# A change to a kernel

A Trainium2 kernel in raw Bass. Each change is traced through the code before it is run; then its result is given, and at the end why.

## The inputs

From the reference program:

~~~python
kernel_name = 'mk_decoder_preln_d2_seqx_r8_54b733'
~~~

The reference program's inputs, by name, type and shape:

~~~text
x: float32 [64, 64, 128]
ctx_1024: float32 [64, 64, 128]
mask_1x1xSxS2_bk0: bool [1, 1, 64, 64]
L0_attn_w_dw: float32 [128, 3]
L0_attn_w_pw: float32 [128, 128]
L0_attn_w_qkv: float32 [384, 128]
L0_attn_w_o: float32 [128, 128]
L0_attn_w_gate: float32 [128, 128]
L0_attn_b_gate: float32 [128]
L0_attn_ln_g: float32 [128]
L0_attn_ln_b: float32 [128]
L0_attn_w_moe_gate: float32 [4, 128]
L0_attn_w1: float32 [4, 512, 128]
L0_attn_b1: float32 [4, 512]
L0_attn_w2: float32 [4, 128, 512]
L0_attn_b2: float32 [4, 128]
L0_xattn_g1: float32 [128]
L0_xattn_b1: float32 [128]
L0_xattn_g2: float32 [128]
L0_xattn_b2: float32 [128]
L0_xattn_Wq: float32 [128, 1024]
L0_xattn_Wkv: float32 [128, 2048]
L0_xattn_Wout: float32 [1024, 128]
L0_ffn_router_w: float32 [8, 128]
L0_ffn_rg: float32 [8, 128, 512]
L0_ffn_ru: float32 [8, 128, 512]
L0_ffn_rd: float32 [8, 512, 128]
L0_ffn_sg: float32 [128, 1024]
L0_ffn_su: float32 [128, 1024]
L0_ffn_sd: float32 [1024, 128]
L1_attn_Wq: float32 [128, 128]
L1_attn_bq: float32 [128]
L1_attn_Wk: float32 [128, 128]
L1_attn_bk: float32 [128]
L1_attn_Wv: float32 [128, 128]
L1_attn_bv: float32 [128]
L1_attn_Wo: float32 [128, 128]
L1_attn_bo: float32 [128]
L1_xattn_Wq: float32 [128, 1024]
L1_xattn_Wk: float32 [128, 1024]
L1_xattn_Wv: float32 [128, 1024]
L1_xattn_Wo: float32 [1024, 128]
L1_xattn_rel_bias: float32 [16, 32]
L1_ffn_router_w: float32 [8, 128]
L1_ffn_router_b: float32 [8]
L1_ffn_expert_w: float32 [8, 128, 128]
L1_ffn_expert_b: float32 [8, 128]
~~~

## The kernel

This version passes the check below. Parts that the changes do not touch are left out, as marked.

~~~python
from contextlib import ExitStack
import concourse.bass as bass
from concourse import mybir
import numpy as np
F32 = mybir.dt.float32
U32 = mybir.dt.uint32
U8 = mybir.dt.uint8
ALU = mybir.AluOpType
ACT = mybir.ActivationFunctionType
AX = mybir.AxisListType
P = 128
D = 128
SEQ = 64
NSEQ = 64
TOKENS = NSEQ * SEQ
TILES = TOKENS // P
# ... lines 17 to 21 left out
HP = H // 2
# ... lines 23 to 45 left out
def over(ap, axis, count):
    shape = list(ap.shape)
    return ap.unsqueeze(axis).broadcast_to(shape[:axis] + [count] + shape[axis:])
# ... lines 49 to 59 left out
        self.rstd = sem(name + "_rstd")
        self.normed = sem(name + "_normed")
def step_of(g, d):
    return g, d
def count(step, per, extra):
    g, d = step
    return per * g + (per * d + extra)
def reach(engine, sem, value):
    if not isinstance(value, int) or value > 0:
        engine.wait_ge(sem, value)
# ... lines 70 to 81 left out
def later(step, n):
    return step_of(step[0], step[1] + n)
def norm_stats(dve, m, step, src, sem, count_of_norms, before, tiles=2):
# ... lines 85 to 93 left out
def norm_root(pool, m, step, sem, count_of_norms, before, tiles=2):
    pool.wait_ge(sem.var, count(step, count_of_norms, before + 1))
    pool.tensor_tensor(m.rstd[:, 0:tiles], m.var_eps[:, 0:tiles], m.minus_half[:, 0:tiles], ALU.pow).then_inc(sem.rstd, 1)
def norm_apply(dve, m, step, src, dst, sem, count_of_norms, before, tiles=2):
    dve.wait_ge(sem.rstd, count(step, count_of_norms, before + 1))
    for t in range(tiles):
        dve.tensor_scalar(dst(t), src(t), m.mean_var[:, t, 0:1], m.rstd[:, t:t + 1],
                          ALU.subtract, ALU.mult).then_inc(sem.normed, 1)
def linear_attention(nc, m):
# ... lines 103 to 110 left out
    with ExitStack() as ctx:
        def sb(name, shape):
            return ctx.enter_context(nc.sbuf_tensor("la_" + name, shape, F32))
        def sem(name):
            return stage_semaphore(nc, m, "la_" + name)
        xn = sb("xn", [P, GT, D])
# ... lines 117 to 138 left out
        top = sb("top", [P, GT])
# ... lines 140 to 148 left out
        ln = NormSemaphores(sem, "ln")
# ... lines 150 to 172 left out
        scores_done = sem("scores_done")
# ... lines 174 to 205 left out
        with nc.Block() as block:
# ... lines 207 to 222 left out
            def _(pe):
# ... lines 224 to 253 left out
                def score(a, rd):
                    if a is None:
                        return
                    if rd == 0:
                        pe.wait_ge(kpar_ready, count(a, 2, 2))
                    else:
                        pe.wait_ge(scores_ready, count(a, ROUNDS, rd))
                    pe.wait_ge(qpairs_ready, count(a, ROUNDS, rd + 1))
                    for b in range(2):
                        for r in range(2):
                            rows = slice(HALF * r, HALF * r + HALF)
                            mm = pe.matmul(SCORES[r][:, HL * SEQ * b:HL * SEQ * (b + 1)],
                                           kpar[rows, 2 * rd + b].rearrange("p a n -> p (a n)"),
                                           qpairs[rows, rd % 2, b].rearrange("p i q -> p (i q)"), start=True, stop=True)
                    mm.then_inc(scores_done, 1)
# ... lines 269 to 363 left out
            def _(act):
# ... lines 365 to 368 left out
                def activate(e, which):
                    if e is None:
                        return
                    for n in which:
# ... lines 373 to 377 left out
                        act.activation(hid[:, n // F0 % 2, n % F0, :], HIDDEN[n % 2], ACT.Silu,
                                       bias=w["b1"][:, n:n + 1]).then_inc(hid_ready, 1)
# ... lines 380 to 447 left out
            def _(dve):
                dve.wait_ge(m.loaded_x, 16)
                def row(step):
                    return lambda t: m.X[:, bass.ds(count(step, GT, t), 1), :]
# ... lines 452 to 461 left out
                def body(a, e, nxt):
# ... lines 463 to 504 left out
                    else:
# ... lines 506 to 510 left out
                        for rd in range(ROUNDS):
# ... lines 512 to 514 left out
                            dve.tensor_tensor(scores[:, rd % 2].rearrange("p r b i q -> p (r b i) q"), SCORE_PAIR,
                                              over(w["causal_kq"][:], 1, 2 * HP), ALU.mult).then_inc(scores_ready, 1)
# ... lines 517 to 528 left out
                        dve.tensor_tensor(attnT[:], FIRST, rden[:], ALU.mult).then_inc(attn_ready, 1)
                        dve.wait_ge(gate_ready, count(a, 1, 1))
                        dve.wait_ge(out_done, count(a, 1, 1))
                        dve.scalar_tensor_tensor(out=gate[:], in0=gate[:], scalar=1.0, in1=THIRD,
                                                 op0=ALU.add, op1=ALU.mult).then_inc(gated, 1)
                        dve.wait_ge(gated, count(a, 1, 1))
                        dve.scalar_tensor_tensor(out=x2T[:], in0=gate[:], scalar=0.5, in1=x1T[:],
                                                 op0=ALU.mult, op1=ALU.add).then_inc(x2T_ready, 1)
# ... lines 537 to 547 left out
                    if a is not None:
# ... lines 549 to 554 left out
                        dve.tensor_tensor(gw[:], lg, over(top[:], 2, E0), ALU.subtract).then_inc(gw_step, 1)
# ... lines 556 to 559 left out
                dve.tensor_scalar(half_gate[:], w["b_gate"][:], 0.5, None, ALU.mult).then_inc(half_ready, 1)
                run_groups(dve, body)
                dve.wait_ge(b2_added, GROUPS)
def latent_attention(nc, m):
    w = m.w
    STEPS = TILES // 2
    SB = 2 * P // SEQ
    NS = 2 * P
    KEYS = 2 * SEQ
    UNITS = 8
    UP = HP // 2
    PROJ = HP
    FOLDS = 4
    NORMS = 3
    LEAD = 2
    LAG = 2
    with ExitStack() as ctx:
        def sb(name, shape):
            return ctx.enter_context(nc.sbuf_tensor("xa_" + name, shape, F32))
# ... lines 579 to 585 left out
        xn = sb("xn", [P, 2, D])
# ... lines 587 to 590 left out
        probs = sb("probs", [P, 4, UP, KEYS])
        probsT = sb("probsT", [P, 2, UP * P])
        top = sb("top", [P, 4, UP])
# ... lines 594 to 597 left out
        ln = NormSemaphores(sem, "ln")
# ... lines 599 to 609 left out
        scores_done = sem("scores_done")
# ... lines 611 to 616 left out
        probs_turned = sem("probs_turned")
# ... lines 618 to 627 left out
        def exists(step):
            return not isinstance(step[0], int) or step[0] + step[1] >= 0
# ... lines 630 to 634 left out
        with nc.Block() as block:
            @block.tensor
            def _(pe):
# ... lines 638 to 646 left out
                def turn_inputs(step):
                    pe.wait_ge(ln.normed, count(step, 2 * NORMS, 2 * NORMS))
# ... lines 649 to 667 left out
                def score(step, k, u):
                    seq, half = unit(u)
                    pe.wait_ge(q_ready, count(step, PROJ, UP * half + UP))
                    for n in range(UP):
                        head = 2 * (UP * half + n)
                        mm = pe.matmul(bank(u % 2)[:, KEYS * n:KEYS * n + KEYS],
                                       qT[:, k, seq, head:head + 2, :].rearrange("p a q -> p (a q)"),
                                       kvT[:, k, seq, :], start=True, stop=True)
                    mm.then_inc(scores_done, 1)
                def turn(step, u):
# ... lines 678 to 681 left out
                    mm.then_inc(probs_turned, 1)
# ... lines 683 to 696 left out
                def turn_share(share):
                    pe.wait_ge(lns.normed, count(share, 2, 2))
# ... lines 699 to 738 left out
            def _(act):
                act.wait_ge(m.loaded_latent, m.loaded_latent_all)
                def inputs(step, k):
                    act.wait_ge(kv_turned, count(step, 1, 1))
                    for n in range(2):
                        act.activation(kvT[:, k, :, SEQ * n:SEQ * n + SEQ],
                                       seqs_of(bank(IN_BANK)[:, NS * n:NS * n + NS]), ACT.Identity,
                                       bias=w["x_affine"][:, 2 * n + 1:2 * n + 2], scale=w["x_affine"][:, 2 * n:2 * n + 1])\
# ... lines 747 to 759 left out
                def body(step, k, ahead):
                    share = later(step, -LAG)
                    for s in range(UNITS if ahead >= 0 else 4):
# ... lines 763 to 765 left out
                        if here and s >= 2 or before and s < 2:
                            u = s - 2
                            act.wait_ge(probs_turned, count(step, UNITS, u + 1))
# ... lines 769 to 799 left out
            def _(pool):
# ... lines 801 to 807 left out
                def body(step, k, ahead):
                    for s in range(UNITS if ahead >= 0 else 1):
                        if s >= 1 or not is_first(step):
                            u = s - 1
                            pool.wait_ge(inverse_ready, count(step, UNITS, u + 1))
                            pool.tensor_tensor(probs[:, u % 4], probs[:, u % 4], over(total[:, u % 4], 2, KEYS),
                                               ALU.mult).then_inc(probs_ready, 1)
# ... lines 815 to 827 left out
                pool.wait_ge(share_kept, 2 * STEPS)
            @block.vector
            def _(dve):
                dve.wait_ge(m.loaded_ctx, 16)
                def normed_share(share, part):
# ... lines 833 to 838 left out
                    else:
# ... lines 840 to 843 left out
                        dve.tensor_copy(m.share_var[:, at], m.mean_var[:, 0:2, 1]).then_inc(noted, 1)
                        dve.tensor_copy(m.share_rstd[:, at], m.rstd[:, 0:2]).then_inc(noted, 1)
                def normed(step, part):
                    def row(x):
                        return lambda t: x[:, bass.ds(count(step, 2, t), 1), :]
                    if part == 1:
                        reach(dve, kv_turned, count(step, 1, 0))
                        norm_apply(dve, m, step, row(m.C), lambda t: cn[:, t, :], ln, NORMS, 0)
                    if part == 2:
                        norm_apply(dve, m, step, row(m.X), lambda t: xn[:, t, :], ln, NORMS, 1)
                    if part == 4:
                        norm_apply(dve, m, step, lambda t: xn[:, t, :], lambda t: lat[:, t, :], ln, NORMS, 2)
                    if part == 0:
                        norm_stats(dve, m, step, row(m.C), ln, NORMS, 0)
                    if part == 1:
                        norm_stats(dve, m, step, row(m.X), ln, NORMS, 1)
                    if part == 3:
                        dve.wait_ge(ln.normed, count(step, 2 * NORMS, 4))
                        norm_stats(dve, m, step, lambda t: xn[:, t, :], ln, NORMS, 2)
                def body(step, k, ahead):
                    for s in range(UNITS if ahead >= 0 else 5):
                        here, before = ahead >= 0, not is_first(step)
                        if here and s >= 1 or before and s < 1:
                            u = s - 1
                            dve.wait_ge(exp_ready, count(step, UNITS, u + 1))
                            dve.tensor_reduce(total[:, u % 4], probs[:, u % 4], AX.X, ALU.add).then_inc(sum_ready, 1)
                            dve.wait_ge(sum_ready, count(step, UNITS, u + 1))
                            dve.reciprocal(total[:, u % 4], total[:, u % 4]).then_inc(inverse_ready, 1)
                        if here:
                            scores = bank(s % 2).rearrange("p (h k) -> p h k", k=KEYS)
                            dve.wait_ge(scores_done, count(step, UNITS, s + 1))
# ... lines 875 to 896 left out
                dve.wait_ge(x_added, STEPS)
                dve.wait_ge(noted, 2 * (STEPS - 1))
# ... lines 899 to 910 left out
def route_and_share(nc, m):
    w = m.w
    T = TILES
    UNITS = FS * GROUPS
# ... lines 915 to 917 left out
    with ExitStack() as ctx:
        def sb(name, shape, dtype=F32):
            return ctx.enter_context(nc.sbuf_tensor("rt_" + name, shape, dtype))
# ... lines 921 to 927 left out
        top = sb("top", [P, T])
# ... lines 929 to 946 left out
        ln = NormSemaphores(sem, "ln")
# ... lines 948 to 964 left out
        with nc.Block() as block:
# ... lines 966 to 974 left out
            def _(pe):
                pe.wait_ge(m.loaded_shared, 32)
                def turn_last():
                    pe.wait_ge(ln.normed, LAST)
# ... lines 979 to 1052 left out
            def _(dve):
# ... lines 1054 to 1058 left out
                def note_last():
                    dve.tensor_copy(m.share_var[:, T - LAST:], m.mean_var[:, 0:LAST, 1]).then_inc(noted, 1)
                    dve.tensor_copy(m.share_rstd[:, T - LAST:], m.rstd[:, 0:LAST]).then_inc(noted, 1)
                def scale_logits(part):
                    if part == 0:
                        dve.wait_ge(noted, 2)
                        dve.tensor_tensor(mean_square[:], m.share_var[:], m.share_rstd[:], ALU.mult).then_inc(routed, 1)
                        done(1)
                        dve.tensor_tensor(mean_square[:], mean_square[:], m.share_rstd[:], ALU.mult).then_inc(routed, 1)
# ... lines 1068 to 1070 left out
                    if part == 2:
                        dve.wait_ge(logits_done, 1)
                        dve.wait_ge(rms_ready, 1)
                        dve.tensor_tensor(prob[:], bank(ROUTE_BANK)[:, 0:E1 * T].rearrange("p (t e) -> p e t", e=E1),
                                          over(inverse_rms[:], 1, E1), ALU.mult).then_inc(routed, 1)
                def softmax(part):
                    if part == 0:
# ... lines 1078 to 1080 left out
                        dve.tensor_tensor(prob[:], prob[:], over(top[:], 1, E1), ALU.subtract).then_inc(routed, 1)
# ... lines 1082 to 1086 left out
                    if part == 2:
                        done(8)
                        dve.tensor_tensor(prob[:], prob[:], over(top[:], 1, E1), ALU.mult).then_inc(routed, 1)
                def pick(part, j, values, made):
# ... lines 1091 to 1093 left out
                    if part == 1:
                        done(made + 1)
                        dve.tensor_tensor(equal[:], values[:], over(ranked[:, j, :], 1, E1), ALU.is_equal).then_inc(routed, 1)
                        done(made + 2)
                        dve.tensor_tensor(equal[:], equal[:], over(w["left_ids"][:], 2, T), ALU.mult).then_inc(routed, 1)
                    if part == 2:
# ... lines 1100 to 1102 left out
                        dve.tensor_tensor(chosen[:, j], equal[:], over(first[:], 1, E1), ALU.is_equal).then_inc(routed, 1)
                def without_first():
                    done(14)
                    dve.scalar_tensor_tensor(out=rest[:], in0=chosen[:, 0], scalar=-2.0, in1=prob[:],
                                             op0=ALU.mult, op1=ALU.add).then_inc(routed, 1)
                def weigh(part):
# ... lines 1109 to 1112 left out
                    if part == 1:
# ... lines 1114 to 1116 left out
                        dve.tensor_tensor(m.pair_weights[:], ranked[:], over(pair_sum[:], 1, 2), ALU.mult).then_inc(routed, 1)
                def place(part):
                    if part == 0:
# ... lines 1120 to 1123 left out
                        dve.tensor_tensor(summed[:], summed[:], counts, ALU.subtract).then_inc(routed, 1)
                    if part == 1:
# ... lines 1126 to 1128 left out
                        dve.tensor_scalar(beyond[:], summed[:], float(CAP), float(4 * SLOTS), ALU.is_ge, ALU.mult).then_inc(routed, 1)
                    if part == 2:
                        dve.tensor_tensor(slot[:], summed[:], over(w["expert_base"][:], 2, T), ALU.add).then_inc(routed, 1)
                        done(29)
                        dve.tensor_tensor(slot[:], slot[:], beyond[:], ALU.add).then_inc(routed, 1)
                    if part == 3:
                        done(30)
                        dve.tensor_tensor(pair_slot[:], chosen[:], over(slot[:], 1, 2), ALU.mult).then_inc(routed, 1)
# ... lines 1137 to 1199 left out
def run_experts(nc, m):
    HALF = CAP // 2
    UNITS = 2 * FR
    w = m.w
    with ExitStack() as ctx:
        def sb(name, shape):
            return ctx.enter_context(nc.sbuf_tensor("ex_" + name, shape, F32))
# ... lines 1207 to 1228 left out
        with nc.Block() as block:
# ... lines 1230 to 1299 left out
            def _(dve):
                def body(e, k, ahead):
                    if ahead < 0:
                        return
                    for n in range(UNITS):
                        f, half = n // 2, n % 2
                        dve.wait_ge(silu_ready, count(e, UNITS, n + 1))
                        dve.tensor_tensor(mid[:, f, HALF * half:HALF * half + HALF], bank(UP_BANK + 2 * (n % 3))[:, 0:HALF],
                                          silu[:, n % 3, :], ALU.mult).then_inc(mid_ready, 1)
# ... lines 1309 to 1311 left out
def biased_buffers(nc, m, ctx):
    b = Shared()
    INNER_TILES = 2
    def sb(name, shape, dtype=F32):
        return ctx.enter_context(nc.sbuf_tensor("ba_" + name, shape, dtype))
    def sem(name):
        return stage_semaphore(nc, m, "ba_" + name)
    b.scaled_mask = sb("scaled_mask", [P, SEQ])
    b.bias = sb("bias", [P, HP, SEQ])
    b.xn = sb("xn", [P, 4, D])
# ... lines 1322 to 1325 left out
    b.ln = NormSemaphores(sem, "ln")
# ... lines 1327 to 1334 left out
def causal_attention(nc, m, biased):
    w = m.w
    STEPS = TILES // 2
    NS = 2 * P
    SB = NS // SEQ
    UNITS = 2
# ... lines 1341 to 1348 left out
    with ExitStack() as ctx:
        def sb(name, shape):
            return ctx.enter_context(nc.sbuf_tensor("ca_" + name, shape, F32))
# ... lines 1352 to 1358 left out
        xn = sb("xn", [P, 2, D])
# ... lines 1360 to 1365 left out
        probs = sb("probs", [P, 2, 2 * HP, SEQ])
        probsT = sb("probsT", [P, 2, 2, J, P])
        top = sb("top", [P, 2, 2 * HP])
# ... lines 1369 to 1375 left out
        ln = NormSemaphores(sem, "ln")
# ... lines 1377 to 1396 left out
        scores_done = sem("scores_done")
# ... lines 1398 to 1400 left out
        probs_turned = sem("probs_turned")
# ... lines 1402 to 1427 left out
        with nc.Block() as block:
            @block.sync
            def _(sp):
# ... lines 1431 to 1435 left out
                for par in range(2):
                    sp.dma_start(m.skewed[par].rearrange("h (r e) -> h r e", e=OFFSETS),
                                 over(by_offset[:, OFFSETS * par:OFFSETS * par + OFFSETS], 1, SEQ)).then_inc(offsets_stored, 16)
# ... lines 1439 to 1445 left out
            def _(pe):
# ... lines 1447 to 1470 left out
                def next_rows():
                    pe.wait_ge(biased.ln.normed, NEXT_NORMS)
# ... lines 1473 to 1475 left out
                def next_queries(n):
                    if n == 0:
                        pe.wait_ge(biased.in_ready, 1)
                    if n == 1:
                        pe.wait_ge(less_top, UNITS * STEPS)
# ... lines 1481 to 1483 left out
                def next_inputs():
                    pe.wait_ge(biased.ln.normed, 2 * NEXT_NORMS)
# ... lines 1486 to 1491 left out
                def turn_rows(step, k):
                    pe.wait_ge(ln.normed, count(step, 2, 2))
# ... lines 1494 to 1517 left out
                def score(step, k, u):
                    for c in range(4):
                        for g in range(QUARTERS):
                            rows = slice(QUARTER * g, QUARTER * g + QUARTER)
                            pe.matmul(bank(g)[QUARTER * c:QUARTER * c + QUARTER, 0:NS], w["ident"][rows, rows],
                                      over(w["causal_bias"][rows, c % 2, :], 1, 2 * QP), start=True, stop=False)
                    for b in range(2):
                        for g in range(QUARTERS):
                            rows = slice(QUARTER * g, QUARTER * g + QUARTER)
                            mm = pe.matmul(bank(g)[:, P * b:P * b + P], qpar[rows, k, 2 * u + b].rearrange("p a q -> p (a q)"),
                                           kpairs[rows, k, 2 * u + b].rearrange("p i n -> p (i n)"), start=False, stop=(b == 1))
                    mm.then_inc(scores_done, 1)
                def turn(step, u, b):
# ... lines 1531 to 1537 left out
                    mm.then_inc(probs_turned, 1)
# ... lines 1539 to 1629 left out
            def _(act):
# ... lines 1631 to 1635 left out
                def copies_q(step, k):
                    act.wait_ge(qk_done, count(step, 1, 1))
                    for par in range(2):
                        act.activation(qpar[:, k, :, par, :], seqs_of(bank(QK_BANK)[:, 0:NS]), ACT.Identity,
                                       bias=qbias[:, par:par + 1], scale=w["parity"][:, par:par + 1]).then_inc(q_ready, 1)
                def copies_k(step, k):
                    for i in range(QP):
                        act.activation(kpairs[:, k, :, i, :], seqs_of(bank(QK_BANK)[:, NS:]), ACT.Identity,
                                       bias=kbias[:, i:i + 1], scale=w["pair_quarter"][:, i:i + 1]).then_inc(kpairs_ready, 1)
# ... lines 1645 to 1652 left out
                def copy_turned(step, u, b):
                    if b == 0:
                        reach(act, attn_done, count(step, UNITS, u - 1))
                    act.wait_ge(probs_turned, count(step, 2 * UNITS, 2 * u + b + 1))
                    act.activation(probsT[:, u, b].rearrange("p j n -> p (j n)"), bank(TURN_BANK), ACT.Copy)\
                        .then_inc(probsT_ready, 1)
                def exp(step, u):
                    act.wait_ge(less_top, count(step, UNITS, u + 1))
                    act.activation(probs[:, u], probs[:, u], ACT.Exp, scale=float(DH0) ** -0.5).then_inc(exp_ready, 1)
# ... lines 1662 to 1703 left out
                act.activation(tiles_of(out_bias[0:1, :]), over(bank(1)[0:1, 0:D], 1, 2), ACT.Copy).then_inc(out_bias_ready, 1)
# ... lines 1705 to 1715 left out
            def _(pool):
# ... lines 1717 to 1724 left out
                def combine(step, k):
                    pool.wait_ge(weight_ready, count(step, 1, 1))
                    pool.wait_ge(gathered[k], count(step, 8 * PAIRS, 8 * PAIRS * (2 - k)))
                    pool.tensor_tensor(got[:, k], got[:, k], over(weight[:, k], 2, D), ALU.mult).then_inc(combined, 1)
# ... lines 1729 to 1752 left out
            def _(dve):
                def row(step):
                    return lambda t: m.X[:, bass.ds(count(step, 2, t), 1), :]
# ... lines 1756 to 1759 left out
                def next_normed(first):
                    reach(dve, biased.in_turned, first)
                    norm_apply(dve, m, step_of(0, first), next_tile(first), lambda t: biased.xn[:, t, :], biased.ln, 1, 0, NEXT_NORMS)
# ... lines 1763 to 1765 left out
                def scale_mask():
# ... lines 1767 to 1769 left out
                    dve.tensor_scalar(hidden[:], mask[:], 1.0, -LOWEST, ALU.subtract, ALU.mult).then_inc(bias_step, 1)
                    dve.tensor_scalar(biased.scaled_mask[:], mask[:], DHX ** -0.5, None, ALU.mult).then_inc(bias_step, 1)
                def mask_bias():
                    dve.wait_ge(bias_loaded, 32)
                    dve.tensor_tensor(biased.bias[:], m.bias_values[:].rearrange("p (h k) -> p h k", h=HP), over(mask[:], 1, HP),
                                      ALU.mult).then_inc(bias_step, 1)
                    dve.wait_ge(bias_step, 4)
                    dve.tensor_tensor(biased.bias[:], biased.bias[:], over(hidden[:], 1, HP), ALU.add).then_inc(biased.bias_ready, 1)
# ... lines 1778 to 1784 left out
                def stats(step):
                    dve.wait_ge(combined, count(step, ADDS, ADDS))
                    norm_stats(dve, m, step, row(step), ln, 1, 0)
                def normed(step):
                    reach(dve, hT_turned, count(step, 1, 0))
                    norm_apply(dve, m, step, row(step), lambda t: xn[:, t, :], ln, 1, 0)
                def softmax(step, u):
                    def by_quarter(ap):
                        return ap.rearrange("p (g n) k -> p g n k", g=QUARTERS)
                    scores = m.ps[:, 0:QUARTERS, 0:NS].rearrange("p g (n k) -> p g n k", k=SEQ)
                    dve.wait_ge(scores_done, count(step, UNITS, u + 1))
                    dve.tensor_reduce(top[:, u].rearrange("p (g n) -> p g n", g=QUARTERS), scores, AX.X, ALU.max).then_inc(top_ready, 1)
                    reach(dve, probs_turned, count(step, 2 * UNITS, 2 * u - 2))
                    dve.wait_ge(top_ready, count(step, UNITS, u + 1))
                    dve.tensor_tensor(by_quarter(probs[:, u]), scores, by_quarter(over(top[:, u], 2, SEQ)), ALU.subtract)\
                        .then_inc(less_top, 1)
                def normalise(step, k):
# ... lines 1802 to 1804 left out
                    dve.tensor_tensor(attnT[:], bank(ATTN_BANK)[:, 0:NS], rden[:], ALU.mult).then_inc(attn_ready, 1)
# ... lines 1806 to 1810 left out
                def body(step, k, ahead):
# ... lines 1812 to 1826 left out
                    if ahead >= 2:
                        normed(later(step, 2))
# ... lines 1829 to 1846 left out
                dve.tensor_scalar(qbias[:], w["parity"][:], w["c_bias"][:, 0:1], None, ALU.mult).then_inc(spread_bias_ready, 1)
                dve.tensor_scalar(kbias[:], w["pair_quarter"][:], w["c_bias"][:, 1:2], None, ALU.mult).then_inc(spread_bias_ready, 1)
                for first in range(2):
# ... lines 1850 to 1852 left out
                    normed(step_of(0, first))
                run_steps(dve, STEPS, body, DEPTH, LEAD)
                dve.wait_ge(x_added, STEPS)
def biased_attention(nc, m, b):
    w = m.w
    STEPS = TILES // 2
    NS = 2 * P
    UNITS = 4
    UH = HP // 2
# ... lines 1862 to 1864 left out
    NORMS = 4
    LEAD = 3
    LAG = 2
    with ExitStack() as ctx:
        def sb(name, shape, dtype=F32):
            return ctx.enter_context(nc.sbuf_tensor("ba_" + name, shape, dtype))
        def sem(name):
            return stage_semaphore(nc, m, "ba_" + name)
        scaled_mask, bias, xn, inT = b.scaled_mask, b.bias, b.xn, b.inT
# ... lines 1874 to 1878 left out
        probs = sb("probs", [P, 4, UH, 2, SEQ])
        probsT = sb("probsT", [P, 2, UH, P])
        top = sb("top", [P, 4, 2 * UH])
        total = sb("total", [P, 4, 2 * UH])
# ... lines 1883 to 1885 left out
        ln, bias_ready, in_turned, in_ready = b.ln, b.bias_ready, b.in_turned, b.in_ready
        proj_done, proj_even, proj_odd = b.proj_done, b.proj_even, b.proj_odd
        rows_ready = sem("rows_ready")
        scores_done = sem("scores_done")
        masked = sem("masked")
        biased = sem("biased")
# ... lines 1892 to 1897 left out
        probs_turned = sem("probs_turned")
# ... lines 1899 to 1919 left out
        def exists(step):
            return not isinstance(step[0], int) or step[0] + step[1] >= 0
        def by_head(u):
            return probs[:, u % 4].rearrange("p h b k -> p (h b) k")
        with nc.Block() as block:
            @block.tensor
            def _(pe):
                pe.wait_ge(m.loaded_biased, 32)
                pe.wait_ge(m.loaded_top, 16)
                def turn_inputs(step):
                    pe.wait_ge(ln.normed, count(step, NORMS, NORMS))
                    pe.wait_ge(rows_ready, count(step, 1, -1))
                    copied(pe, step, -2)
                    for n, src in enumerate((xn, rows)):
# ... lines 1934 to 1953 left out
                def score(k, u):
                    t, half = unit(u)
                    at = slice(SEQ * t, SEQ * t + SEQ)
                    for n in range(UH):
                        for seq in range(2):
                            part = slice(SEQ * seq, SEQ * seq + SEQ)
                            for par in range(2):
                                head = 2 * (UH * half + n) + par
                                mm = pe.matmul(bank(seq)[SEQ * par:SEQ * par + SEQ, SEQ * n:SEQ * n + SEQ],
                                               qT[k][part, head, at], kT[k][part, head, at], start=True, stop=True)
                    mm.then_inc(scores_done, 1)
                def turn(step, u):
                    reach(pe, probs_ready, count(step, UNITS, u + 1))
                    reach(pe, probsT_ready, count(step, UNITS, u))
                    for n in range(UH):
                        mm = pe.transpose(bank(TURN_BANK)[:, P * n:P * n + P],
                                          probs[:, u % 4, n].rearrange("p b k -> p (b k)"), w["ident"][:])
                    mm.then_inc(probs_turned, 1)
                def attend(k, u):
                    t, half = unit(u)
                    for n in range(UH):
                        for par in range(2):
                            head = 2 * (UH * half + n) + par
# ... lines 1977 to 1984 left out
                    reach(pe, attn_ready, count(step, UNITS, u))
                def project(step, t):
                    pe.wait_ge(attn_ready, count(step, UNITS, 2 * t + 2))
                    if t == 0:
                        reach(pe, x_added, count(step, 1, 0))
                    for hp in range(HP):
                        mm = pe.matmul(bank(OUT_BANK)[:, P * t:P * t + P], attnT[:, t, hp, :], w["bo1"][:, hp, :],
# ... lines 1992 to 1998 stand in the diff
                    mm.then_inc(top_turned, 1)
                def top_logits(top):
                    pe.wait_ge(topT_ready, count(top, 1, 1))
                    for t in range(2):
                        mm = pe.matmul(bank(OUT_BANK)[:, NS + E1 * t:NS + E1 * t + E1],
                                       topT[:, t, :], w["router1"][:], start=True, stop=True)
                    mm.then_inc(top_logits_done, 1)
                def body(step, k, ahead):
                    here, before = ahead >= 0, not is_first(step)
                    top = later(step, -LAG)
                    for s in range(UNITS):
                        if ahead >= 1:
                            projection(later(step, 1), PER_SLOT * s)
# ... lines 2012 to 2017 stand in the diff
                            if s == 3 and exists(top):
                                pe.wait_ge(topT_ready, count(top, 1, 1))
                            project(later(step, -1), s // 2)
                        if s == 3 and exists(top):
# ... lines 2022 to 2032 stand in the diff
                            attendable(step, s - 3)
                        if ahead >= 1:
                            projection(later(step, 1), PER_SLOT * s + 2)
                        if s == UNITS - 1 and ahead >= 2:
                            turn_inputs(later(step, 2))
                        if attends:
                            attend(k if s >= 3 else 1 - k, s - 3)
                for n in range(STEPS + 1):
                    body(step_of(0, n), n % 2, min(2, STEPS - 1 - n))
                turn_top(step_of(0, STEPS - 1))
                top_logits(step_of(0, STEPS - 1))
            @block.scalar
            def _(act):
# ... lines 2046 to 2056 left out
                def body(step, k, ahead):
                    here, before = ahead >= 0, not is_first(step)
                    top = later(step, -LAG)
                    for s in range(UNITS):
                        if ahead >= 1:
                            copy(later(step, 1), 1 - k, PER_SLOT * s)
                        if s == 2 and exists(top):
                            top_rows(top)
                        if here and s >= 2 or before and s < 2:
                            u = s - 2
                            act.wait_ge(probs_turned, count(step, UNITS, u + 1))
# ... lines 2068 to 2075 left out
                        if here and s >= 3 or before and s < 3:
# ... lines 2077 to 2081 left out
                            act.activation(attnT[:, t, UH * half:UH * half + UH, :].rearrange("p h (b q) -> p b h q", q=SEQ),
                                           m.ps[:, ATTN_BANK:ATTN_BANK + 2, 0:UH * SEQ].rearrange("p b (h q) -> p b h q", q=SEQ),
                                           ACT.Copy).then_inc(attn_ready, 1)
                        if here:
                            act.wait_ge(less_top, count(step, UNITS, s + 1))
                            act.activation(probs[:, s % 4], probs[:, s % 4], ACT.Exp).then_inc(exp_ready, 1)
                run_steps(act, STEPS, body, lead=LEAD)
                top_rows(step_of(0, STEPS - 1))
            @block.gpsimd
            def _(pool):
                pool.wait_ge(m.loaded_ctx, 16)
                def inputs(step):
                    norm_root(pool, m, step, ln, 1, 0, NORMS)
                    reach(pool, in_turned, count(step, 1, 0))
                    pool.tensor_copy(rows[:], m.C[:, bass.ds(count(step, 2, 0), 2), :]).then_inc(rows_ready, 1)
                def keep_top(top):
                    pool.wait_ge(topT_ready, count(top, 1, 1))
# ... lines 2099 to 2119 stand in the diff
                            norm_root(pool, m, later(step, 2), ln, 1, 0, NORMS)
                pool.wait_ge(bias_ready, 1)
                run_steps(pool, STEPS, body, lead=LEAD)
                norm_root(pool, m, step_of(0, STEPS + LAG + 1), ln, 1, 0, NORMS)
                keep_top(step_of(0, STEPS - 2))
                keep_top(step_of(0, STEPS - 1))
            @block.vector
            def _(dve):
                dve.wait_ge(m.loaded_top, 16)
                def row(step):
                    def tile(t):
                        src = later(step, -2 - LAG) if t >= 2 else step
                        if isinstance(step[0], int):
                            src = step_of(0, min(max(src[0] + src[1], 0), STEPS - 1))
                        return m.X[:, bass.ds(count(src, 2, t % 2), 1), :]
                    return tile
                def stats(step):
                    top = later(step, -2 - LAG)
# ... lines 2138 to 2150 stand in the diff
                                      bank(OUT_BANK)[:, NS:NS + 2 * E1].rearrange("p (t e) -> p t e", e=E1),
                                      over(w["router_b"][:], 1, 2), ALU.add).then_inc(top_logits_ready, 1)
                def copy(step, k, n):
                    if n % 2:
                        dve.wait_ge(proj_done, count(step, PROJ, n + 1))
                        dve.tensor_copy(projected(k, n), proj_bank(n)).then_inc(proj_odd, 1)
                def body(step, k, ahead):
                    here, before = ahead >= 0, not is_first(step)
# ... lines 2159 to 2164 stand in the diff
                            dve.tensor_reduce(total[:, u % 4], by_head(u), AX.X, ALU.add).then_inc(sum_ready, 1)
                            dve.wait_ge(sum_ready, count(step, UNITS, u + 1))
# ... lines 2167 to 2184 stand in the diff
                            dve.wait_ge(top_ready, count(step, UNITS, s + 1))
                            dve.tensor_tensor(by_head(s), by_head(s), over(top[:, s % 4], 2, SEQ), ALU.subtract)\
                                .then_inc(less_top, 1)
                        if s == 3 and exists(later(step, -LAG)):
                            top_scores(later(step, -LAG))
                        if s == 3 and before:
                            dve.wait_ge(out_done, count(step, 2, 0))
                            out = m.X[:, bass.ds(count(step, 2, -2), 2), :]
                            dve.tensor_tensor(out, bank(OUT_BANK)[:, 0:NS].rearrange("p (t n) -> p t n", n=P), out, ALU.add)\
# ... lines 2194 to 2200 stand in the diff
    w = m.w
    BUFFERS = 3
    ADDS = 3
    with ExitStack() as ctx:
        def sb(name, shape, dtype=F32):
            return ctx.enter_context(nc.sbuf_tensor("te_" + name, shape, dtype))
        def sem(name):
            return stage_semaphore(nc, m, "te_" + name)
        prob = sb("prob", [P, TILES, E1])
        top = sb("top", [P, TILES])
# ... lines 2211 to 2234 left out
        def experts(t):
            first_bank = 2 * (t % BUFFERS)
            return m.ps[:, first_bank:first_bank + 2, :].rearrange("p a n -> p (a n)").rearrange("p (e d) -> p e d", e=E1)
        with nc.Block() as block:
# ... lines 2239 to 2247 left out
            def _(pe):
# ... lines 2249 to 2267 left out
                def bias(g):
# ... lines 2269 to 2271 left out
                for g in range(GROUPS):
# ... lines 2273 to 2279 left out
                    bias(g)
# ... lines 2281 to 2323 left out
            def _(dve):
                def route():
# ... lines 2326 to 2328 left out
                    dve.tensor_tensor(prob[:], lg[:], over(top[:], 2, E1), ALU.subtract).then_inc(routed, 1)
# ... lines 2330 to 2333 left out
                    dve.tensor_tensor(chosen[:], prob[:], over(top[:], 2, E1), ALU.is_equal).then_inc(routed, 1)
# ... lines 2335 to 2337 left out
                    dve.tensor_tensor(prob[:], chosen[:], over(w["left_ids"][:], 1, TILES), ALU.mult).then_inc(routed, 1)
                    dve.wait_ge(routed, 7)
                    dve.tensor_reduce(first[:], prob[:], AX.X, ALU.max).then_inc(routed, 1)
                    dve.tensor_tensor(top[:], top[:], total[:], ALU.mult).then_inc(routed, 1)
                    dve.wait_ge(routed, 8)
                    dve.tensor_tensor(chosen[:], prob[:], over(first[:], 2, E1), ALU.is_equal).then_inc(reduced, 1)
                    dve.wait_ge(routed, 9)
                    dve.wait_ge(reduced, 1)
                    dve.tensor_tensor(chosen[:], chosen[:], over(top[:], 2, E1), ALU.mult).then_inc(routed, 1)
                    dve.wait_ge(routed, ROUTED)
                def add_experts(n):
                    t = 2 * n
                    dve.wait_ge(experts_done, t + 1)
                    dve.tensor_tensor(products[:, n % 2], experts(t), over(chosen[:, t, :], 2, D), ALU.mult).then_inc(multiplied, 1)
# ... lines 2352 to 2355 left out
                    row = m.X[:, t, :]
                    dve.tensor_tensor(row, row, summed[:, n % 2, :], ALU.add).then_inc(added, 1)
# ... lines 2358 to 2381 left out
def decoder(nc, dram, out):
    with ExitStack() as ctx:
# ... lines 2384 to 2386 left out
        def sb(name, shape, dtype=F32):
            return ctx.enter_context(nc.sbuf_tensor(name, shape, dtype))
        def sem(name):
            return ctx.enter_context(nc.semaphore(name))
        m.X = sb("X", [P, TILES, D])
        m.C = sb("C", [P, TILES, D])
        m.ps = ctx.enter_context(nc.psum_tensor("ps", [P, 8, 512], F32))
        m.bank = lambda n: m.ps[:, n, :]
        m.bn = sb("bn", [P, GT, 6])
        m.mean_var = sb("mean_var", [P, GT, 2])
        m.var_eps = sb("var_eps", [P, GT])
        m.rstd = sb("rstd", [P, GT])
# ... lines 2399 to 2499 left out
def bucket_rows():
# ... lines 2501 to 2508 left out
    row = np.arange(P)[:, None, None]
# ... lines 2510 to 2581 left out
~~~

## The check

Each version is built for the chip and then run in the instruction-level simulator with its race detector on. The run must end, and the outputs must be finite and agree with the reference within bounds. A version can fail by a data race, a semaphore race, a deadlock, NaN or inf, wrong values, a read of memory that it has not written, or a refusal by the build. The simulator fills memory that was never written with NaN and refuses most reads of bytes that still belong to an earlier tile.

## Change 1, to the kernel above

~~~diff
--- before.py
+++ after.py
@@ -1992,7 +1992,8 @@
                                        start=(hp == 0), stop=(hp == HP - 1))
                     mm.then_inc(out_done, 1)
                 def turn_top(top):
-                    pe.wait_ge(ln.normed, count(top, NORMS, NORMS * (LAG + 3)))
+                    without_inputs = max(top[0] + top[1] + LAG + 2 - STEPS, 0)
+                    pe.wait_ge(ln.normed, count(top, NORMS, NORMS * (LAG + 3) - 2) - 2 * without_inputs)
                     reach(pe, top_logits_ready, count(top, 1, 0))
                     for t in range(2):
                         mm = pe.transpose(bank(OUT_BANK)[:, NS + P * t:NS + P * t + P], xn[:, 2 + t, :], w["ident"][:])
@@ -2012,6 +2013,9 @@
                         if s == 0 and ahead == 0:
                             copied(pe, step, PROJ - 2)
                             copied(pe, step, PROJ - 1)
+                        if ahead == 0:
+                            reach(pe, masked, count(step, UNITS, s))
+                            score(k, s)
                         if s == 2 and exists(top):
                             turn_top(top)
                         if before and s % 2:
@@ -2022,11 +2026,9 @@
                             top_logits(top)
                         if here and s >= 2 or before and s < 2:
                             turn(step, s - 2)
-                        if here:
+                        if ahead >= 1:
                             reach(pe, masked, count(step, UNITS, s))
-                        if ahead >= 1:
                             projection(later(step, 1), PER_SLOT * s + 1)
-                        if here:
                             score(k, s)
                         attends = here and s >= 3 or before and s < 3
                         if attends:
@@ -2099,21 +2101,25 @@
                     reach(pool, keep_begun, count(top, 1, 0))
                     pool.tensor_tensor(m.pool_spare[:, 0, :], m.minus_half[:], m.minus_half[:], ALU.add).then_inc(keep_begun, 1)
                     pool.tensor_copy(m.turned_rows[:, bass.ds(count(top, 2, 0), 2), :], topT[:]).then_inc(topT_kept, 1)
+                def add_bias(step, u):
+                    part = bias[:, UH * (u % 2):UH * (u % 2) + UH, :]
+                    pool.wait_ge(masked, count(step, UNITS, u + 1))
+                    pool.tensor_tensor(probs[:, u % 4], probs[:, u % 4], over(part, 2, 2), ALU.add).then_inc(biased, 1)
                 def body(step, k, ahead):
                     if ahead < 0:
                         keep_top(later(step, -LAG - 1))
                     for s in range(UNITS if ahead >= 0 else 1):
                         if s == 0 and ahead >= 0 and exists(later(step, -LAG - 1)):
                             keep_top(later(step, -LAG - 1))
+                        if ahead == 0:
+                            add_bias(step, s)
                         if s >= 1 or not is_first(step):
                             u = s - 1
                             pool.wait_ge(inverse_ready, count(step, UNITS, u + 1))
                             pool.tensor_tensor(by_head(u), by_head(u), over(total[:, u % 4], 2, SEQ), ALU.mult)\
                                 .then_inc(probs_ready, 1)
-                        if ahead >= 0:
-                            part = bias[:, UH * (s % 2):UH * (s % 2) + UH, :]
-                            pool.wait_ge(masked, count(step, UNITS, s + 1))
-                            pool.tensor_tensor(probs[:, s % 4], probs[:, s % 4], over(part, 2, 2), ALU.add).then_inc(biased, 1)
+                        if ahead >= 1:
+                            add_bias(step, s)
                         if ahead >= 2 and s == 0:
                             inputs(later(step, 2))
                         elif s == 0:
@@ -2138,13 +2144,24 @@
                     if exists(top):
                         dve.wait_ge(x_added, count(top, 1, 1))
                     norm_stats(dve, m, step, row(step), ln, 1, 0, NORMS)
-                def normed(step):
+                def normed(step, tiles):
                     top = later(step, -2 - LAG)
-                    if not isinstance(step[0], int) or step[0] + step[1] <= STEPS:
+                    dve.wait_ge(ln.rstd, count(step, 1, 1))
+                    if 0 in tiles:
+                        if isinstance(step[0], int) and step[0] + step[1] >= STEPS:
+                            return
                         reach(dve, in_turned, count(step, 1, 0))
-                    if exists(top):
+                    if 2 in tiles and exists(top):
                         reach(dve, top_turned, count(top, 1, 0))
-                    norm_apply(dve, m, step, row(step), lambda t: xn[:, t, :], ln, 1, 0, NORMS)
+                    for t in tiles:
+                        dve.tensor_scalar(xn[:, t, :], row(step)(t), m.mean_var[:, t, 0:1], m.rstd[:, t:t + 1],
+                                          ALU.subtract, ALU.mult).then_inc(ln.normed, 1)
+                def mask_scores(step, u):
+                    dve.wait_ge(scores_done, count(step, UNITS, u + 1))
+                    reach(dve, probs_turned, count(step, UNITS, u - 3))
+                    dve.tensor_tensor(probs[:, u % 4].rearrange("p n b k -> p b n k"),
+                                      m.ps[:, 0:2, 0:UH * SEQ].rearrange("p b (n k) -> p b n k", k=SEQ),
+                                      over(over(scaled_mask[:], 1, UH), 1, 2), ALU.mult).then_inc(masked, 1)
                 def top_scores(top):
                     dve.wait_ge(top_logits_done, count(top, 1, 1))
                     dve.tensor_tensor(m.top_logits[:, bass.ds(count(top, 2, 0), 2), :],
@@ -2159,6 +2176,8 @@
                     for s in range(UNITS):
                         if ahead >= 1:
                             copy(later(step, 1), 1 - k, PER_SLOT * s)
+                        if ahead == 0:
+                            mask_scores(step, s)
                         if here and s >= 1 or before and s < 1:
                             u = s - 1
                             dve.wait_ge(exp_ready, count(step, UNITS, u + 1))
@@ -2167,18 +2186,15 @@
                             dve.reciprocal(total[:, u % 4], total[:, u % 4]).then_inc(inverse_ready, 1)
                         if ahead >= 1:
                             copy(later(step, 1), 1 - k, PER_SLOT * s + 1)
-                        if here:
-                            dve.wait_ge(scores_done, count(step, UNITS, s + 1))
-                            reach(dve, probs_turned, count(step, UNITS, s - 3))
-                            dve.tensor_tensor(probs[:, s % 4].rearrange("p n b k -> p b n k"),
-                                              m.ps[:, 0:2, 0:UH * SEQ].rearrange("p b (n k) -> p b n k", k=SEQ),
-                                              over(over(scaled_mask[:], 1, UH), 1, 2), ALU.mult).then_inc(masked, 1)
+                        if s == 1:
+                            normed(later(step, 2), (2, 3))
                         if ahead >= 1:
+                            mask_scores(step, s)
                             copy(later(step, 1), 1 - k, PER_SLOT * s + 2)
                         if s == 0:
                             stats(later(step, 2))
                         if s == 1:
-                            normed(later(step, 2))
+                            normed(later(step, 2), (0, 1))
                         if here:
                             dve.wait_ge(biased, count(step, UNITS, s + 1))
                             dve.tensor_reduce(top[:, s % 4], by_head(s), AX.X, ALU.max).then_inc(top_ready, 1)
@@ -2194,7 +2210,7 @@
                                 .then_inc(x_added, 1)
                 run_steps(dve, STEPS, body, lead=LEAD)
                 stats(step_of(0, STEPS + LAG + 1))
-                normed(step_of(0, STEPS + LAG + 1))
+                normed(step_of(0, STEPS + LAG + 1), (2, 3))
                 top_scores(step_of(0, STEPS - 1))
                 dve.wait_ge(top_logits_ready, STEPS)
 def top_expert(nc, m):
~~~

### Trace

1. Hunks in order.
   - `turn_top`: a new wait value on `ln.normed`.
   - PE body: at `ahead == 0`, the `masked` wait and `score(k, s)` move before `turn_top`, `project` and `turn`. Banks 0 and 1 are touched.
   - Pool: `add_bias` is factored out. At `ahead == 0` it precedes the `inverse_ready` multiply.
   - DVE `normed`: takes a list of tiles, and skips tiles 0 and 1 for steps at or past STEPS.
   - `mask_scores` is factored out. At `ahead == 0` it runs before the sum and reciprocal.
   - DVE body: `normed(later(step, 2), (2, 3))` comes first, then `(0, 1)` later in slot 1.
   - Tail: only `(2, 3)` for step 19.

2. Constants. TOKENS is 4096, TILES is 32, STEPS is 16, UNITS is 4, NORMS is 4, LAG is 2. PE runs n = 0..16 with `ahead = min(2, 15 - n)`, so `ahead == 0` is n = 15 only. The body of `run_steps` is left out; its calls use the same `ahead` meaning.

3. Does the `ln.normed` count still match? The previous stage waits for `NEXT_NORMS` and `2 * NEXT_NORMS`. `turn_inputs` at count(step, 4, 4) then requires 12 for step 2, after the 8 of steps 0 and 1 together. Body n adds four increments for step n+2: tiles 2 and 3, then 0 and 1.
   - n = 2, top = 0: DVE has 16 from steps 0..3, then step 4 tiles 2 and 3 give 18. PE waits 0 + 18 - 0 = 18. Equal.
   - n = 8, top = 6: steps 0..9 give 40, plus 2 is 42. PE waits 24 + 18 = 42.
   - n = 14, top = 12: steps 0..15 give 64, plus 2 is 66. PE waits 48 + 18 - 0 = 66.
   - n = 15, top = 13: 68. PE waits 52 + 18 - 2 = 68.
   - n = 16, top = 14: 70. PE waits 56 + 18 - 4 = 70.
   - Last, top = 15: the tail gives 72. PE waits 60 + 18 - 6 = 72.
   
   Each value is reached exactly by the pair that the transpose reads.

4. Is `max(top[0] + top[1] + ...)` legal on a symbolic step? The PE loop is `for n in range(STEPS + 1): body(step_of(0, n), ...)`, so both parts are Python ints.

5. Does `turn_inputs` still see tiles 0 and 1? It waits 4·step + 4. For step 15 that is 64, met by the second pair in DVE body 13. No later `turn_inputs` exists, because it needs `ahead >= 2`. Skipped tiles are never read.

6. Could a symbolic step reach `STEPS` without the early return? The old code read `m.X` at `count(step, 2, t)` for a symbolic step without clamping, so a symbolic step at or past 16 would already leave X's range. Clamping applies only to int steps, where the return works too.

7. Might another waiter expect the old totals? Steps 16 to 19 now add 2 each instead of 4. Printed waiters in this stage are `turn_inputs` and `turn_top`. The lines of `norm_stats` are left out. Its need would be mean_var reuse, which follows DVE reads in the same queue; if it held a wait on `sem.normed` at 4·step, step 17 would stall at 66 against 68. Nothing printed shows such a wait. The printed explicit wait `dve.wait_ge(ln.normed, count(step, 2 * NORMS, 4))` stands at a caller, outside the helper. This remains a small unseen risk.

8. WAR on `xn`. Tiles 2 and 3 in body n hold top n-2 and wait `top_turned` >= n-2, which is `turn_top(n-3)` in PE body n-1. Tail: `top_turned` >= 15, met by `turn_top(14)` in body 16. Tiles 0 and 1 wait `in_turned` >= n+2, which is `turn_inputs(n+1)` in body n-1. The first pair drops the `in_turned` wait, but its bytes are xn[:, 2:4], which only `turn_top` reads. For n = 0 and 1, no top exists and no reader is pending.

9. RAW for the first pair. `dve.wait_ge(ln.rstd, count(step, 1, 1))` opens `normed`. Pool makes it by `norm_root` in its slot 0, after the `var` wait fed by `stats` in DVE slot 0. The X rows of top n-2 were waited on in `stats` through `x_added`. No RAW edge is missing.

10. Can moving `normed` ahead of `mask_scores(step, 1)` deadlock? DVE waits for rstd n+2. Pool slot 0 needs masked 4n+1 (DVE slot 0), inverse 4n (DVE slot 0), then var (DVE slot 0). All are behind DVE. Its `top_turned` and `in_turned` needs come from PE body n-1, whose later items wait on DVE body n-1, or on units reduced in DVE slot 0. Slot 3 of PE body n-1 turns unit 1 and attends unit 0. No cycle forms.

11. Body 15, PE. Slot s waits masked >= 60+s, then scores. Is bank 0 or 1 still being read? The count says the DVE mask of the preceding unit has completed, so the PSUM skill page's bank rule is met for that reader. Slot 0 has `copied(... PROJ - 2)` and `copied(... PROJ - 1)` still before the score, so q and k are ready. No projection runs at `ahead == 0`. The score writes banks 0 and 1 while ACT reads `ATTN_BANK` and `TURN_BANK`; their numbers are left out, but the old scores also ran beside those reads.

12. Body 15, DVE. `mask_scores(15, s)` waits scores 61+s and probs_turned 57+s. For s = 0 that is unit 56, whose slot is probs[0], turned in PE body 14 slot 2. For s = 3, 60 means unit 59, turned in PE body 15 slot 1. That turn needs the Pool multiply of unit 59, in Pool slot 0 after `add_bias(15, 0)`, which needs the mask of slot 0. It advances.

13. Body 15, Pool. `add_bias(15, s)` needs only masked 61+s. DVE has issued it before waiting `exp_ready` for s-1. ACT exp of s-1 needs less_top of s-1, from DVE slot s-1, after biased s-1. In slot 1: mask 1, wait exp 0, reciprocal 0; Pool adds bias 1, then multiplies unit 0. ACT slot 1 first waits probs_turned for unit -1, turned in PE slot 1 after the Pool slot 0 multiply. ACT slot 2 waits for unit 0, turned in PE slot 2 after score 2, masked 62 and turn_top(13) at 68; DVE slot 1 gives both. No cycle.

14. `project` at s = 3 needs attn_ready 60, from ACT slot 2, after PE attended unit -1 in slot 2. Moving score 3 ahead adds only masked 63, from DVE slot 2. DVE slot 2 needs exp 1 (ACT slot 1) and biased 2 (Pool slot 2), whose multiply before it needs inverse 0. Satisfied.

15. Does an earlier `turn_top` meet a DVE read of `OUT_BANK`? DVE's reads there are in slot 3 of body n-1, ahead of the first pair in the queue. The completed increments of `normed` order them, since the Trainium skill's PSUM page calls VectorE's queue strict FIFO and the Vector page says the next op waits for the pipe. The next DVE reads wait `top_logits_done` and `out_done`.

16. Operands. `mask_scores` has one PSUM input and an SBUF mask, with fp32 output in SBUF. `add_bias` on Pool is SBUF only. The tensor_scalar operands match `norm_apply`'s. Closure names `masked`, `biased`, `bias` and `scaled_mask` exist in the function.

17. Weighing. The riskiest access is the transpose of `xn[:, 2 + t, :]` under the new count; step 3 closes it, with 66, 68, 70 and 72 matching in the tail. The residual risk lies in left-out helper lines. The forecast is a pass.

Verdict before the run: it passes the check (chance of passing: 86 in 100).

### Result

The version passed the check.

## Why change 1 passed

A near version failed with a data race:

~~~text
RaceCondition: Single-core race (core 0)
WRITE(X) without proper synchronization with prior op READ(X) which is DVE instruction #2834, but this WRITE is only synchronized with DVE instructions through #2833.
Prior Instruction I-16207 : DVE TensorScalarPtr wait:S[ba_ln_rstd]>=19 out=[dt.float32@ba_xn_set:[[512, 128], [1, 128]]] in=[dt.float32@X_set+3840:[[4096, 128], [1, 128]], dt.float32@mean_var_set:[[8, 128], [1, 1]], dt.float32@rstd_set:[[4, 128], [1, 1]]] op0=AluOpType.subtract reverse0=False op1=AluOpType.mult reverse1=False apply_transpose=False is_tensor_scalar_addr=False is_scalar_tensor_tensor=False is_tensor_tensor_scan=False negate_second_output=False  update:S[ba_ln_normed]++1
[cut]
~~~

From that version to this one:

~~~diff
--- before.py
+++ after.py
@@ -1993,5 +1993,6 @@
                     mm.then_inc(out_done, 1)
                 def turn_top(top):
-                    pe.wait_ge(ln.normed, count(top, NORMS, NORMS * (LAG + 3) - 2))
+                    without_inputs = max(top[0] + top[1] + LAG + 2 - STEPS, 0)
+                    pe.wait_ge(ln.normed, count(top, NORMS, NORMS * (LAG + 3) - 2) - 2 * without_inputs)
                     reach(pe, top_logits_ready, count(top, 1, 0))
                     for t in range(2):
@@ -2147,5 +2148,7 @@
                     top = later(step, -2 - LAG)
                     dve.wait_ge(ln.rstd, count(step, 1, 1))
-                    if 0 in tiles and (not isinstance(step[0], int) or step[0] + step[1] <= STEPS):
+                    if 0 in tiles:
+                        if isinstance(step[0], int) and step[0] + step[1] >= STEPS:
+                            return
                         reach(dve, in_turned, count(step, 1, 0))
                     if 2 in tiles and exists(top):
~~~

The easiest place to break is the end, where steps past the last still run `normed`. `row` clamps them to `STEPS - 1`, so tiles 0 and 1 would reread X tiles 30 and 31. The near version did that. Its message shows a read at `X_set+3840`, and 3840/128 is tile 30. The wait `S[ba_ln_rstd]>=19` is step 18, normalised in body 16.

The writer is cut from the message. It is likely the slot 3 `tensor_tensor(out, ...)` of body 16, whose `count(step, 2, -2)` is 30. Its `out_done` wait follows PE's `project`, which follows `turn_top(14)`. There the near version waits 56 + 18 = 74: steps 0 to 17 give 72, and step 18's tiles 2 and 3 give 74. The following tile 0 read is not covered, which fits "only synchronized with DVE instructions through #2833". The message supplies the deciding rule: DVE's queue order alone does not order that write after the read.

Before the change, one wait covered all four tiles. Now `step[0] + step[1] >= STEPS` with `return` removes the reads, and `- 2 * without_inputs` lowers the wait to the 70 that is actually reached. By count, the return without that subtraction would leave PE short (not run).

On a chip. No chip run of this version is shown, and a pass in the simulator leaves that open.

The trace in hindsight. Step 3's counts hold: 66, 68, 70 and 72 are recounted and match what DVE posts in bodies 14 to 16 and the tail. Step 5 says of the dropped tiles "Skipped tiles are never read", which holds.

The reasons are incomplete. Step 8 checks overwriting for `xn` only, and step 9 checks X rows only for reads after writes. Neither asks whether a late read of X tile 30 precedes the final addition into X, the fault that the skip removes. The result settles step 7's doubt about the left-out `norm_stats` lines for this check. Steps 2, 7 and 11 leaned on left-out lines: `run_steps`, `norm_stats` and the bank numbers.

To carry over. When one group of increments is split and a consumer waits for only the first part, list every buffer that the second part reads, clamped tail steps included, and find what orders a later write to it; if the tail part is dropped, recount the waits.
